# A change to a kernel

A Trainium2 kernel in raw Bass. Each change is traced through the code before it is run; then its result is given, and at the end why.

## The inputs

From the reference program:

~~~python
kernel_name = 'mk_perceiver_d2_seqx_r2_81bd69'
~~~

The reference program's inputs, by name, type and shape:

~~~text
x: float32 [4, 128, 512]
ctx_1024: float32 [4, 2048, 512]
mask_BxS2_bk0: bool [4, 2048]
L0_xattn_Wq: float32 [512, 512]
L0_xattn_bq: float32 [512]
L0_xattn_Wk: float32 [512, 512]
L0_xattn_bk: float32 [512]
L0_xattn_Wv: float32 [512, 512]
L0_xattn_bv: float32 [512]
L0_xattn_Wo: float32 [512, 512]
L0_xattn_bo: float32 [512]
L0_attn_mask: bool [1024, 1024]
L0_attn_Wq: float32 [512, 512]
L0_attn_bq: float32 [512]
L0_attn_Wk: float32 [512, 512]
L0_attn_bk: float32 [512]
L0_attn_Wv: float32 [512, 512]
L0_attn_bv: float32 [512]
L0_attn_Wo: float32 [512, 512]
L0_attn_bo: float32 [512]
L0_ffn_clip_x: float32 [1]
L0_ffn_clip_down: float32 [1]
L0_ffn_w_gate: float32 [1408, 512]
L0_ffn_w_up: float32 [1408, 512]
L0_ffn_w_down: float32 [512, 1408]
L1_xattn_ln_x_g: float32 [512]
L1_xattn_ln_x_b: float32 [512]
L1_xattn_ln_l_g: float32 [512]
L1_xattn_ln_l_b: float32 [512]
L1_xattn_Wq: float32 [512, 1024]
L1_xattn_Wkv: float32 [512, 2048]
L1_xattn_Wout: float32 [1024, 512]
L1_xattn_ln_o_g: float32 [512]
L1_xattn_ln_o_b: float32 [512]
L1_attn_W_qkv: float32 [1536, 512]
L1_attn_b_qkv: float32 [1536]
L1_ffn_w1: float32 [512, 2048]
L1_ffn_b1: float32 [2048]
L1_ffn_w2: float32 [2048, 512]
L1_ffn_b2: float32 [512]
~~~

## The kernel

This version passes the check below. Parts that the changes do not touch are left out, as marked.

~~~python
from contextlib import ExitStack
import concourse.bass as bass
from concourse import mybir
P = 128
B = 4
D = 512
KT = D // P
SKV = 2048
CH = 512
NCH = B * SKV // CH
H = 16
F0 = 1408
# ... lines 13 to 17 left out
X_SCALE = 16.0
W_SCALE = 64.0
UNSCALE = 1.0 / (X_SCALE * W_SCALE)
# ... lines 21 to 33 left out
def at_least(c, n):
    return c >= n if isinstance(c, int) else True
def before_last(c, n):
    return c + n < NCH if isinstance(c, int) else True
def batch_of(c):
    return c // (SKV // CH)
# ... lines 40 to 52 left out
def layer_norm(nc, g, name, src, z, zT=None, affine=None, after=None):
    with ExitStack() as ctx:
# ... lines 55 to 60 left out
        with nc.Block() as block:
# ... lines 62 to 88 left out
            def _(act):
                act.wait_ge(var_done, 1)
                nc.scalar.activation(std[:], veps[:], ACT.Sqrt).then_inc(std_done, 1)
                if zT is not None:
                    for k in (0, 1):
# ... lines 94 to 96 left out
                        else:
                            nc.scalar.activation(zT[:, k, :], g.PS[:, k, :], ACT.Identity,
                                                 bias=affine[1][:, k:k + 1], scale=affine[0][:, k:k + 1])\
# ... lines 100 to 132 left out
def add_product(nc, g, name, aT, w_dram, tiles, bias_dram=None):
    with ExitStack() as ctx:
        m = Memory(nc, ctx, name)
        w, bias = m.sb("w", [P, tiles, D]), m.sb("bias", [P, D])
        w_in, bias_in = m.sem("w_in"), m.sem("bias_in")
        product, based, added = m.sem("product"), m.sem("based"), m.sem("added")
        with nc.Block() as block:
            @block.sync
            def _(sp):
                if bias_dram is not None:
                    sp.dma_start(bias[:], bias_dram.broadcast_to([P, D])).then_inc(bias_in, 16)
# ... lines 144 to 153 left out
            def _(dve):
                if bias_dram is not None:
                    dve.wait_ge(bias_in, 16)
                    for b in range(B):
                        nc.vector.tensor_tensor(g.x[:, b, :], g.x[:, b, :], bias[:], ALU.add).then_inc(based, 1)
# ... lines 159 to 163 left out
def split_weights(nc, g, name, jobs):
    with ExitStack() as ctx:
# ... lines 166 to 170 left out
        with nc.Block() as block:
# ... lines 172 to 178 left out
            def _(act):
                for i, (w, hi, lo) in enumerate(jobs):
                    act.wait_ge(loaded[i % 2], 16 * (i // 2 + 1))
                    nc.scalar.activation(hi, raw[:, i % 2, 0:hi.shape[1]], ACT.Copy, scale=W_SCALE)\
# ... lines 183 to 189 left out
def context_attention_0(nc, g, d):
    DH, HG, W = D // H, 4, 33
    UNITS = 8
    S0, J0, O0 = 0, 4, 6
    with ExitStack() as ctx:
# ... lines 195 to 203 left out
        with ExitStack() as sub:
# ... lines 205 to 211 left out
            with nc.Block() as block:
# ... lines 213 to 232 left out
                def _(act):
                    act.wait_ge(scaled, 1)
                    for f in range(KT):
                        act.wait_ge(product, f + 1)
                        nc.scalar.activation(qf[:, f, :], g.PS[:, f, :], ACT.Identity, bias=bqs[:, f:f + 1],
                                             scale=DH ** -0.5).then_inc(q_done, 1)
                    act.wait_ge(cleared, 2)
                    act.wait_ge(q_done, KT)
                    for f in range(KT):
                        for h in range(HG):
                            r = slice(h * DH, (h + 1) * DH)
                            nc.scalar.copy(q_hi[r, :, f, h * P:(h + 1) * P],
                                           qf[r, f, :].rearrange("p (b n) -> p b n", b=B)).then_inc(hi_done, 1)
                @block.vector
                def _(dve):
                    dve.wait_ge(loaded, 48)
                    nc.vector.tensor_scalar(bqs[:], bq[:], DH ** -0.5, None, ALU.mult).then_inc(scaled, 1)
                    for f in range(KT):
                        for h in range(HG):
                            r = slice(h * DH, (h + 1) * DH)
                            dve.wait_ge(hi_done, f * HG + h + 1)
                            nc.vector.tensor_tensor(q_lo[r, :, f, h * P:(h + 1) * P],
                                                    qf[r, f, :].rearrange("p (b n) -> p b n", b=B),
                                                    q_hi[r, :, f, h * P:(h + 1) * P], ALU.subtract)\
                                .then_inc(lo_done, 1)
        with ExitStack() as sub:
            s = Memory(nc, sub, "a0c")
            cf = [s.sb(f"cf{i}", [P, KT * CH]) for i in range(2)]
            c_hi = [s.sb(f"c_hi{i}", [P, KT, CH], F16) for i in range(2)]
            c_lo = [s.sb(f"c_lo{i}", [P, KT, CH], F16) for i in range(2)]
            kf = s.sb("kf", [P, KT, CH])
            k_hi = [s.sb(f"k_hi{i}", [P, KT, CH], F16) for i in range(2)]
            k_lo = [s.sb(f"k_lo{i}", [P, KT, CH], F16) for i in range(2)]
            v_hi = [s.sb(f"v_hi{i}", [P, CH // P, H, W], F16) for i in range(2)]
            v_lo = [s.sb(f"v_lo{i}", [P, CH // P, H, W], F16) for i in range(2)]
            r = s.sb("r", [P, 4, 2 * BANK])
            p_hi, p_lo = s.sb("p_hi", [P, 4, 2 * BANK], F16), s.sb("p_lo", [P, 4, 2 * BANK], F16)
            loaded = [s.sem("loaded0"), s.sem("loaded1")]
            ones_set, c_hi_done, c_lo_done = s.sem("ones_set"), s.sem("c_hi_done"), s.sem("c_lo_done")
            k_product, v_product = s.sem("k_product"), s.sem("v_product")
            kf_done, k_hi_done, k_lo_done = s.sem("kf_done"), s.sem("k_hi_done"), s.sem("k_lo_done")
            v_hi_done, v_lo_done = s.sem("v_hi_done"), s.sem("v_lo_done")
            scores, neg_done, ln_done, exp_done = s.sem("scores"), s.sem("neg_done"), s.sem("ln_done"), s.sem("exp_done")
            p_done, p_hi_done, p_lo_done = s.sem("p_done"), s.sem("p_hi_done"), s.sem("p_lo_done")
            outputs, acc_done, passed = s.sem("outputs"), s.sem("acc_done"), s.sem("passed")
            def whole(chunk, eng, fori=True):
                chunk(0, 0)
                chunk(1, 1)
                with eng.Fori(1, NCH // 2 - 1) as i:
                    chunk(i * 2, 0)
# ... lines 283 to 294 stand in the diff
                    whole(load, sp)
                @block.gpsimd
# ... lines 297 to 308 stand in the diff
                        if at_least(c, 2):
                            pool.wait_ge(scores, UNITS * (c - 1))
                        gate()
                        nc.gpsimd.tensor_scalar(k_hi[e][:, f, :], kf[:, f, :], 1.0, 0.0, ALU.mult, ALU.add)\
                            .then_inc(k_hi_done, 1)
# ... lines 314 to 323 stand in the diff
                                key_hi(c + 1, 1 - e, u - 1)
                            pool.wait_ge(p_done, UNITS * c + u + 1)
                            if at_least(c, 1) or u >= 4:
                                pool.wait_ge(outputs, UNITS * c + u - 3)
# ... lines 328 to 335 stand in the diff
                    def key_f32(c, e, f):
                        act.wait_ge(k_product, 4 * c + f + 1)
                        if at_least(c, 1):
                            act.wait_ge(k_hi_done, 4 * (c - 1) + f + 1)
                            act.wait_ge(k_lo_done, 4 * (c - 1) + f + 1)
                        nc.scalar.activation(kf[:, f, :], g.PS[:, J0 + f % 2, :], ACT.Identity,
                                             bias=bk[:, f:f + 1], scale=UNSCALE).then_inc(kf_done, 1)
                    def value_hi(c, e, t):
                        act.wait_ge(v_product, 4 * c + t + 1)
                        if at_least(c, 2):
                            act.wait_ge(outputs, UNITS * (c - 1))
                        nc.scalar.activation(v_hi[e][:, t, :, 0:DH], g.PS[:, J0 + t % 2, :], ACT.Copy,
                                             scale=UNSCALE).then_inc(v_hi_done, 1)
                    def evacuate(c, e, n):
                        key_f32(c, e, n) if n < 4 else value_hi(c, e, n - 4)
                    nc.scalar.preload_act_table_set(LN_EXP_SET)
                    for n in range(8):
# ... lines 353 to 363 stand in the diff
                        if before_last(c, 1):
                            evacuate(c + 1, 1 - e, UNITS - 1)
# ... lines 366 to 375 stand in the diff
                            dve.wait_ge(k_hi_done, 4 * c + n + 1)
                            nc.vector.tensor_tensor(k_lo[e][:, n, :], kf[:, n, :], k_hi[e][:, n, :], ALU.subtract)\
                                .then_inc(k_lo_done, 1)
                        else:
                            t = n - 4
                            dve.wait_ge(v_hi_done, 4 * c + t + 1)
                            nc.vector.scalar_tensor_tensor(
# ... lines 383 to 391 stand in the diff
                                                       in1=r[:, u % 4, :], op0=ALU.max, op1=ALU.add)\
                            .then_inc(p_done, 1)
                    def p_low(c, u):
                        dve.wait_ge(p_hi_done, UNITS * c + u + 1)
                        nc.vector.tensor_tensor(p_lo[:, u % 4, :], r[:, u % 4, :], p_hi[:, u % 4, :], ALU.subtract)\
                            .then_inc(p_lo_done, 1)
                    def accumulate(c):
                        for half in range(2):
                            dve.wait_ge(outputs, UNITS * c + 7 + half)
                            a = acc[:, bass.ds(batch_of(c), 1), 8 * half:8 * half + 8, :]\
# ... lines 402 to 418 stand in the diff
                                add_positive(c - 1, UNITS - 1)
                            if u >= 2:
                                p_low(c, u - 2)
                            elif at_least(c, 1):
# ... lines 423 to 432 stand in the diff
                    add_positive(NCH - 1, UNITS - 1)
                    p_low(NCH - 1, UNITS - 2)
                    p_low(NCH - 1, UNITS - 1)
                    accumulate(NCH - 1)
                @block.tensor
# ... lines 438 to 444 stand in the diff
                            pe.wait_ge(v_lo_done, 4 * c)
                        if 2 <= n <= 5:
                            pe.wait_ge(kf_done, 4 * c + n - 1)
                        if n >= 6:
                            pe.wait_ge(v_lo_done, 4 * c + n - 5)
                        out = g.PS[:, J0 + n % 2, :]
                        step = 0
                        for i, j in ((0, 0), (0, 1), (1, 0)):
                            for k in range(KT):
                                x = (c_hi, c_lo)[j][e]
                                if n < 4:
                                    mm = nc.tensor.matmul(out, wk[i][:, k, n * P:(n + 1) * P], x[:, k, :],
                                                          start=(step == 0), stop=(step == 11))
                                else:
                                    t = n - 4
                                    mm = nc.tensor.matmul(out, x[:, k, t * P:(t + 1) * P], wv[i][:, k, :],
                                                          start=(step == 0), stop=(step == 11))
                                step += 1
                        mm.then_inc(k_product if n < 4 else v_product, 1)
                    def score(c, e, u):
                        if u == 0:
                            pe.wait_ge(k_lo_done, 4 * c + 4)
                        if at_least(c, 1) or u >= 2:
                            pe.wait_ge(p_done, UNITS * c + u - 1)
                        t, half = u // 2, u % 2
                        for f in (2 * half, 2 * half + 1):
                            out = g.PS[:, S0 + 2 * (u % 2) + f % 2, :]
                            for step, (k, q) in enumerate(((k_hi, q_hi), (k_hi, q_lo), (k_lo, q_hi))):
                                qb = q[:, bass.ds(batch_of(c), 1), f, :].rearrange("p a n -> p (a n)")
                                mm = nc.tensor.matmul(out, k[e][:, f, t * P:(t + 1) * P], qb,
                                                      start=(step == 0), stop=(step == 2))
                        mm.then_inc(scores, 1)
                    def output(c, e, u):
                        t, half = u // 2, u % 2
                        if u == 0:
                            pe.wait_ge(v_lo_done, 4 * c + 4)
                        if u < 2 and at_least(c, 1):
                            pe.wait_ge(acc_done, 2 * (c - 1) + half + 1)
                        pe.wait_ge(p_lo_done, UNITS * c + u + 1)
                        for h in range(8):
                            out = g.PS[:, O0 + half, h * W:(h + 1) * W]
                            for step, (p, v) in enumerate(((p_hi, v_hi), (p_lo, v_hi), (p_hi, v_lo))):
                                mm = nc.tensor.matmul(out, p[:, u % 4, h * P:(h + 1) * P],
                                                      v[e][:, t, 8 * half + h, :],
                                                      start=(u < 2 and h == 0 and step == 0),
# ... lines 490 to 496 left out
                    def chunk(c, e):
                        for u in range(UNITS):
                            score(c, e, u)
                            if before_last(c, 1):
# ... lines 501 to 531 left out
def linear_attention_0(nc, g, d):
    DH, HG, W = D // H, 4, 33
    with ExitStack() as ctx:
# ... lines 535 to 537 left out
        with ExitStack() as sub:
# ... lines 539 to 542 left out
            bias, bv = s.sb("bias", [P, 2, KT]), s.sb("bv", [P, D])
            ex, pos = s.sb("ex", [P, 2 * KT, D]), s.sb("pos", [P, 2 * KT, D])
            w_in = [s.sem(f"w_in{i}") for i in range(3)]
            product, neg_done, exp_done, pos_done, phi_done = s.sem("product"), s.sem("neg_done"), s.sem("exp_done"), s.sem("pos_done"), s.sem("phi_done")
            cleared, v_done = s.sem("cleared"), s.sem("v_done")
            with nc.Block() as block:
                @block.sync
                def _(sp):
                    sp.dma_start(bias[:, 0, :], d["L0a_bq"]).then_inc(w_in[0], 16)
                    sp.dma_start(bias[:, 1, :], d["L0a_bk"]).then_inc(w_in[1], 16)
# ... lines 553 to 576 left out
                def _(act):
                    for n in range(2 * KT):
                        act.wait_ge(neg_done, n + 1)
                        nc.scalar.activation(ex[:, n, :], ex[:, n, :], ACT.Exp).then_inc(exp_done, 1)
                @block.vector
                def _(dve):
                    def both_signs(n):
                        y_bias = bias[:, n // KT, n % KT:n % KT + 1]
                        dve.wait_ge(product, n + 1)
                        dve.wait_ge(w_in[n // KT], 32)
                        nc.vector.tensor_scalar(ex[:, n, :], g.PS[:, n, :], y_bias, 0.0, ALU.add, ALU.min)\
                            .then_inc(neg_done, 1)
# ... lines 589 to 615 left out
        with ExitStack() as sub:
# ... lines 617 to 619 left out
            tri_in, scores, masked = s.sem("tri_in"), s.sem("scores"), s.sem("masked")
# ... lines 621 to 623 left out
            with nc.Block() as block:
# ... lines 625 to 628 left out
                def _(pe):
                    def score(n):
# ... lines 631 to 633 left out
                        nc.tensor.matmul(g.PS[:, n % 4, :], k[:, f, b * P:(b + 1) * P], q[:, b, f, :],
                                         start=True, stop=True).then_inc(scores, 1)
# ... lines 636 to 652 left out
                def _(dve):
# ... lines 654 to 668 left out
                    for n in range(B * KT):
                        dve.wait_ge(scores, n + 1)
# ... lines 671 to 681 left out
def quantised_weights(nc, g, d, q, scales):
    with ExitStack() as ctx:
# ... lines 684 to 692 left out
        before = {"w_gate": 0, "w_up": FT0, "w_down": 2 * FT0}
        with nc.Block() as block:
# ... lines 695 to 718 left out
            def _(act):
                for j, name in enumerate(names):
# ... lines 721 to 723 left out
                    for i in range(n):
# ... lines 725 to 727 left out
                        nc.scalar.activation(o[:, i, :], w[:, i, :], ACT.Copy, bias=-ROUND).then_inc(int_done, 1)
# ... lines 729 to 750 left out
def quantised_ffn_0(nc, g, d):
    with ExitStack() as ctx:
# ... lines 753 to 774 left out
        with nc.Block() as block:
# ... lines 776 to 787 left out
            def _(act):
                act.wait_ge(clip_in, 32)
                nc.scalar.activation(cexp[:], clip[:], ACT.Exp, scale=-1.0).then_inc(clip_exp, 1)
# ... lines 791 to 794 left out
                for i in range(FT0):
# ... lines 796 to 798 left out
                    nc.scalar.activation(sil[:, i % 2, :], g.PS[:, i % 4, :], ACT.Silu, scale=sgx[:, i:i + 1])\
                        .then_inc(sil_done, 1)
                for i in range(FT0):
                    act.wait_ge(hc_done, i + 1)
                    nc.scalar.activation(hq[:, i, :], hT[:, i, :], ACT.Copy, bias=-ROUND).then_inc(hq_done, 1)
# ... lines 804 to 898 left out
def context_attention_1(nc, g, d):
    HF, DH, W = 2, 64, 65
    FT = H // HF
    NT = CH // P
    UNITS = 16
    GQ = 4
    RING, S0, O0 = 3, 3, 5
# ... lines 906 to 916 left out
    with ExitStack() as ctx:
# ... lines 918 to 922 left out
        x_hi = [m_.sb(f"x_hi{i}", [P, KT, CH], F16) for i in range(2)]
        x_lo = [m_.sb(f"x_lo{i}", [P, KT, CH], F16) for i in range(2)]
# ... lines 925 to 929 left out
        with ExitStack() as sub:
            s = Memory(nc, sub, "a1q")
            lT = s.sb("lT", [P, KT, D])
            with ExitStack() as sub2:
# ... lines 934 to 938 left out
                with nc.Block() as block:
# ... lines 940 to 948 left out
                    def _(dve):
                        nc.vector.memset(negones[:], -1.0).then_inc(made, 1)
                        dve.wait_ge(loaded, 80)
                        nc.vector.tensor_scalar(gx[:], cols[:, 0, :], X_SCALE, None, ALU.mult).then_inc(made, 1)
                        nc.vector.tensor_scalar(bx[:], cols[:, 1, :], X_SCALE, None, ALU.mult).then_inc(made, 1)
# ... lines 954 to 960 left out
            with nc.Block() as block:
# ... lines 962 to 965 left out
                def _(pool):
                    nc.gpsimd.memset(q_hi[:], 0.0).then_inc(cleared, 1)
                    nc.gpsimd.memset(q_lo[:], 0.0).then_inc(cleared, 1)
                    nc.gpsimd.tensor_scalar(x_hi[1][:], lT[:], X_SCALE, 0.0, ALU.mult, ALU.add).then_inc(x_hi_done, 1)
# ... lines 970 to 978 left out
                def _(act):
                    act.wait_ge(cleared, 2)
                    for f in range(FT):
                        act.wait_ge(product, f + 1)
                        nc.scalar.activation(qf[:, f, :], g.PS[:, f, :], ACT.Copy, scale=DH ** -0.5)\
# ... lines 984 to 990 left out
                def _(dve):
# ... lines 992 to 1000 left out
                    nc.vector.scalar_tensor_tensor(out=x_lo[1][:].rearrange("p k n -> p (k n)"),
                                                   in0=lT[:].rearrange("p k n -> p (k n)"), scalar=X_SCALE,
# ... lines 1003 to 1021 left out
        with ExitStack() as sub:
            s = Memory(nc, sub, "a1c")
            cf = s.sb("cf", [P, NT, D])
            mask8 = [s.sb(f"mask8{i}", [P, CH], U8) for i in range(2)]
            maskr, junk = s.sb("maskr", [P, CH], BF16), s.sb("junk", [P, CH], BF16)
            xf = s.sb("xf", [P, 2, CH])
            k_hi = [s.sb(f"k_hi{i}", [P, FT, CH], F16) for i in range(2)]
            k_lo = [s.sb(f"k_lo{i}", [P, FT, CH], F16) for i in range(2)]
# ... lines 1030 to 1059 left out
            with ExitStack() as sub2:
# ... lines 1061 to 1065 left out
                diag_done, scores, exp_done = s2.sem("diag_done"), s2.sem("scores"), s2.sem("exp_done")
                p_hi_done, p_lo_done, outputs, acc_done = (s2.sem("p_hi_done"), s2.sem("p_lo_done"), s2.sem("outputs"),
                                                          s2.sem("acc_done"))
                with nc.Block() as block:
# ... lines 1070 to 1081 left out
                    def _(pe):
# ... lines 1083 to 1092 left out
                        for b in range(B):
# ... lines 1094 to 1103 left out
                            for gq in range(GQ):
# ... lines 1105 to 1107 left out
                                scores_t(pe, 1, lambda q, f: q[:, b, f, :], b, gq, 2 + n % 3).then_inc(scores, 1)
                            if b >= 1:
                                pe.wait_ge(acc_done, 3 * b)
                            for gq in range(GQ):
                                n = GQ * b + gq
                                pe.wait_ge(p_lo_done, n + 1)
                                outputs_of(1, b, gq, n, True, True).then_inc(outputs, 1)
                    @block.scalar
                    def _(act):
                        nc.scalar.preload_act_table_set(LN_EXP_SET)
                        for f in range(8):
                            act.wait_ge(k_product, f + 1)
                            nc.scalar.activation(k_hi[1][:, f, :], g.PS[:, f % RING, :], ACT.Copy, scale=UNSCALE)\
                                .then_inc(k_hi_done, 1)
                        for n in range(8):
                            act.wait_ge(v_product, n + 1)
                            nc.scalar.activation(v_hi[1][:, n // 2, 8 * (n % 2):8 * (n % 2) + 8, 0:DH],
                                                 g.PS[:, (8 + n) % RING, :].rearrange("p (h n) -> p h n", h=8),
                                                 ACT.Copy, scale=UNSCALE).then_inc(v_hi_done, 1)
                        for n in range(B * GQ):
                            act.wait_ge(scores, n + 1)
                            if n >= 2:
                                act.wait_ge(p_lo_done, n - 1)
                            nc.scalar.activation(pf[:, n % 2, :], g.PS[:, 2 + n % 3, :], ACT.Exp).then_inc(exp_done, 1)
                    @block.vector
                    def _(dve):
# ... lines 1134 to 1144 left out
                        for b in range(B):
# ... lines 1146 to 1159 left out
                            if b >= 1:
                                dve.wait_ge(scores, GQ * b)
# ... lines 1162 to 1165 left out
                            for gq in range(GQ):
                                n = GQ * b + gq
                                dve.wait_ge(p_hi_done, n + 1)
                                nc.vector.tensor_tensor(p_lo[:, n % 4, :], pf[:, n % 2, :], p_hi[:, n % 4, :],
                                                        ALU.subtract).then_inc(p_lo_done, 1)
# ... lines 1171 to 1178 left out
            stats_done, aggr_done, var_done, ln_done, y0_done = (s.sem(n) for n in (
                "stats_done", "aggr_done", "var_done", "ln_done", "y0_done"))
# ... lines 1181 to 1187 left out
            scores, exp_done, p_hi_done, p_lo_done = s.sem("scores"), s.sem("exp_done"), s.sem("p_hi_done"), s.sem("p_lo_done")
# ... lines 1189 to 1198 left out
            with nc.Block() as block:
                @block.sync
                def _(sp):
                    def load(c, e):
# ... lines 1203 to 1205 left out
                        sp.dma_start(cf[:].rearrange("p t n -> p (t n)"), d["ctx"][c] if isinstance(c, int)
# ... lines 1207 to 1213 left out
                        sp.dma_start(mask8[e][:], row.broadcast_to([P, CH])).then_inc(mask_in[e], 16)
                    whole(load, sp)
                @block.gpsimd
                def _(pool):
                    def gate():
                        pool.sem_inc(passed, 1)
                    def normalise(c):
                        pool.wait_ge(newton, 5 * (c + 1))
                        gate()
                        for t in range(NT):
                            nc.gpsimd.tensor_scalar(cf[:, t, :], cf[:, t, :], rstd[:, t:t + 1], nmr[:, t:t + 1],
                                                    ALU.mult, ALU.add).then_inc(z_done, 1)
                    def context_hi(c, e, k):
                        pool.wait_ge(x_done, 4 * c + k + 1)
                        if at_least(c, 2):
                            pool.wait_ge(v_product, 8 * (c - 1))
                        gate()
                        nc.gpsimd.tensor_scalar(x_hi[e][:, k, :], xf[:, k % 2, :], 1.0, 0.0, ALU.mult, ALU.add)\
                            .then_inc(x_hi_done, 1)
# ... lines 1233 to 1240 left out
                    for k in range(KT):
                        context_hi(0, 0, k)
                    mask_row(0, 0)
                    normalise(1)
                    for k in range(KT):
                        context_hi(1, 1, k)
                    mask_row(1, 1)
                    def chunk(c, e):
                        for v in range(UNITS):
# ... lines 1250 to 1255 left out
                            if before_last(c, 2) and v == 9:
                                normalise(c + 2)
                            if before_last(c, 2) and v == 11:
                                mask_row(c + 2, e)
                            if before_last(c, 2) and v >= 13:
                                context_hi(c + 2, e, v - 13)
                        if before_last(c, 2):
                            context_hi(c + 2, e, KT - 1)
                    whole(chunk, pool)
                @block.scalar
                def _(act):
                    def context_f32(c, k):
                        act.wait_ge(turned, 4 * c + k + 1)
                        if at_least(c, 1) or k >= 2:
                            act.wait_ge(x_lo_done, 4 * c + k - 1)
                        bank = S0 + k if first(c) else ring_bank("turn", k)
                        nc.scalar.activation(xf[:, k % 2, :], g.PS[:, bank, :], ACT.Identity,
                                             bias=bx[:, k:k + 1], scale=gx[:, k:k + 1]).then_inc(x_done, 1)
                    def evacuate(c, e, n):
                        if n < 8:
                            act.wait_ge(k_product, 8 * c + n + 1)
                            if at_least(c, 2):
                                act.wait_ge(scores, UNITS * (c - 1))
                            nc.scalar.activation(k_hi[e][:, n, :], g.PS[:, ring_bank("keys", n), :], ACT.Copy, scale=UNSCALE)\
                                .then_inc(k_hi_done, 1)
                        else:
                            n -= 8
                            act.wait_ge(v_product, 8 * c + n + 1)
                            if at_least(c, 2):
                                act.wait_ge(outputs, UNITS * (c - 1))
                            nc.scalar.activation(v_hi[e][:, n // 2, 8 * (n % 2):8 * (n % 2) + 8, 0:DH],
                                                 g.PS[:, ring_bank("values", n), :].rearrange("p (h n) -> p h n", h=8),
                                                 ACT.Copy, scale=UNSCALE).then_inc(v_hi_done, 1)
                    def inverse_root(c):
                        act.wait_ge(var_done, c + 1)
                        nc.scalar.activation(lnv[:], veps[:], ACT.Ln).then_inc(ln_done, 1)
                        act.wait_ge(ln_done, c + 1)
                        nc.scalar.activation(y0[:], lnv[:], ACT.Exp, scale=-0.5).then_inc(y0_done, 1)
                    def shrink(c, e):
                        act.wait_ge(drop_done, GQ * (c + 1))
                        nc.scalar.activation(alpha[:, e, :], drop[:], ACT.Exp).then_inc(alpha_done, 1)
                    nc.scalar.preload_act_table_set(LN_EXP_SET)
                    inverse_root(0)
                    for k in range(KT):
                        context_f32(0, k)
                    inverse_root(1)
                    for n in range(UNITS):
                        evacuate(0, 0, n)
                        if n >= UNITS - KT:
                            context_f32(1, n - (UNITS - KT))
                    shrink(0, 0)
                    def chunk(c, e):
# ... lines 1308 to 1313 stand in the diff
                            act.sem_inc(act_passed, 1)
                            nc.scalar.activation(pf[:, v % 2, :], g.PS[:, S0 + v % 2, :], ACT.Exp,
                                                 bias=maskc[:, bass.ds(c * NT + v // 4, 1)]).then_inc(exp_done, 1)
                            if before_last(c, 2) and v == 8:
# ... lines 1318 to 1325 stand in the diff
                            context_f32(c + 2, KT - 1)
                    whole(chunk, act)
                @block.vector
                def _(dve):
                    def moments(c, t):
                        if t == 0:
                            dve.wait_ge(loaded, 16 * (c + 1))
                        if at_least(c, 1):
                            dve.wait_ge(aggr_done, NT * (c - 1) + t + 1)
                        nc.vector.bn_stats(stats[:, t, :], cf[:, t, :]).then_inc(stats_done, 1)
                        if t < NT - 1:
                            return
                        for t in range(NT):
                            dve.wait_ge(stats_done, NT * c + t + 1)
                            if at_least(c, 1):
                                dve.wait_ge(newton, 5 * c)
                            dve.sem_inc(dve_passed, 1)
                            nc.vector.bn_aggr(mv[:, t, :], stats[:, t, :]).then_inc(aggr_done, 1)
                        dve.wait_ge(aggr_done, NT * (c + 1))
                        nc.vector.tensor_scalar(veps[:], mv[:, :, 1], EPS, None, ALU.add).then_inc(var_done, 1)
                    def newton_step(c):
                        dve.wait_ge(y0_done, c + 1)
                        if at_least(c, 1):
                            dve.wait_ge(z_done, NT * c)
                        nc.vector.tensor_tensor(t1[:], veps[:], y0[:], ALU.mult).then_inc(newton, 1)
                        dve.wait_ge(newton, 5 * c + 1)
                        nc.vector.tensor_tensor(t2[:], t1[:], y0[:], ALU.mult).then_inc(newton, 1)
                        dve.wait_ge(newton, 5 * c + 2)
                        nc.vector.tensor_scalar(t3[:], t2[:], -0.5, 1.5, ALU.mult, ALU.add).then_inc(newton, 1)
                        dve.wait_ge(newton, 5 * c + 3)
                        nc.vector.tensor_tensor(rstd[:], y0[:], t3[:], ALU.mult).then_inc(newton, 1)
                        dve.wait_ge(newton, 5 * c + 4)
                        nc.vector.scalar_tensor_tensor(out=nmr[:], in0=mv[:, :, 0], scalar=-1.0, in1=rstd[:],
                                                       op0=ALU.mult, op1=ALU.mult).then_inc(newton, 1)
                    def context_lo(c, e, k):
                        dve.wait_ge(x_hi_done, 4 * c + k + 1)
                        nc.vector.tensor_tensor(x_lo[e][:, k, :], xf[:, k % 2, :], x_hi[e][:, k, :], ALU.subtract)\
                            .then_inc(x_lo_done, 1)
                    def split_lo(c, e, n):
                        if n < 8:
                            dve.wait_ge(k_hi_done, 8 * c + n + 1)
                            nc.vector.scalar_tensor_tensor(out=k_lo[e][:, n, :], in0=g.PS[:, ring_bank("keys", n), :],
                                                           scalar=UNSCALE, in1=k_hi[e][:, n, :], op0=ALU.mult,
                                                           op1=ALU.subtract).then_inc(k_lo_done, 1)
                        else:
                            n -= 8
                            dve.wait_ge(v_hi_done, 8 * c + n + 1)
                            at = (slice(None), n // 2, slice(8 * (n % 2), 8 * (n % 2) + 8), slice(0, DH))
                            nc.vector.scalar_tensor_tensor(
                                out=v_lo[e][at],
                                in0=g.PS[:, ring_bank("values", n), :].rearrange("p (h n) -> p h n", h=8),
                                scalar=UNSCALE, in1=v_hi[e][at], op0=ALU.mult, op1=ALU.subtract).then_inc(v_lo_done, 1)
# ... lines 1378 to 1390 left out
                    def new_top(c, e, gq):
# ... lines 1392 to 1402 left out
                        if at_least(c, 2):
                            dve.wait_ge(scores, UNITS * (c - 1))
# ... lines 1405 to 1411 left out
                    def p_low(c, v):
                        dve.wait_ge(p_hi_done, UNITS * c + v + 1)
                        nc.vector.tensor_tensor(p_lo[:, v % 4, :], pf[:, v % 2, :], p_hi[:, v % 4, :], ALU.subtract)\
                            .then_inc(p_lo_done, 1)
# ... lines 1416 to 1434 left out
                    for k in range(KT):
                        context_lo(0, 0, k)
# ... lines 1437 to 1439 left out
                    for n in range(UNITS):
                        split_lo(0, 0, n)
# ... lines 1442 to 1445 left out
                        if n >= UNITS - KT:
                            context_lo(1, 1, n - (UNITS - KT))
                    def chunk(c, e):
                        if at_least(c, 1):
                            p_low(c - 1, UNITS - 1)
                        for v in range(UNITS):
                            if before_last(c, 1) and v >= 1:
                                split_lo(c + 1, 1 - e, v - 1)
# ... lines 1454 to 1459 left out
                            if before_last(c, 1) and 3 <= v < FT + 3:
# ... lines 1461 to 1463 left out
                            if before_last(c, 2) and v in (1, 2, 5, 7):
                                moments(c + 2, (1, 2, 5, 7).index(v))
                            if before_last(c, 2) and v == 8:
                                newton_step(c + 2)
                            if before_last(c, 2) and v >= 13:
                                context_lo(c + 2, e, v - 13)
                        if before_last(c, 1):
                            split_lo(c + 1, 1 - e, UNITS - 1)
                        if before_last(c, 2):
                            context_lo(c + 2, e, KT - 1)
# ... lines 1474 to 1478 left out
                def _(pe):
                    def freed(c, kind, n):
# ... lines 1481 to 1485 left out
                        if RING_ORDER[i][0] == "turn" and not before_last(c, 1):
# ... lines 1487 to 1496 left out
                    def turn(c, k):
                        if first(c):
                            bank = S0 + k
# ... lines 1500 to 1504 left out
                        for t in range(NT):
                            mm = nc.tensor.transpose(g.PS[:, bank, t * P:(t + 1) * P],
                                                     cf[:, t, k * P:(k + 1) * P], g.ident[:])
                        mm.then_inc(turned, 1)
                    def project(c, e, v):
# ... lines 1510 to 1525 left out
                        if v >= UNITS - KT and before_last(c, 1):
                            turn(c + 1, v - (UNITS - KT))
                    def score(c, e, v):
# ... lines 1529 to 1533 left out
                        scores_t(pe, e, lambda q, f: q[:, bass.ds(batch_of(c), 1), f, :].rearrange("p a n -> p (a n)"),
                                 v // 4, v % 4, S0 + v % 2).then_inc(scores, 1)
                    def output(c, e, v):
# ... lines 1537 to 1540 left out
                        pe.wait_ge(p_lo_done, UNITS * c + v + 1)
# ... lines 1542 to 1547 left out
                    def chunk(c, e):
                        for v in range(UNITS):
                            score(c, e, v)
                            if v == LAG and before_last(c, 1):
# ... lines 1552 to 1556 left out
                            if v != LAG and before_last(c, 1):
# ... lines 1558 to 1609 left out
def self_attention_1(nc, g, d):
    DH, HG, W = D // H, 4, 33
    with ExitStack() as ctx:
        m = Memory(nc, ctx, "s1")
        qT, kd, v = m.sb("qT", [P, KT, D]), m.sb("kd", [P, B, KT, HG * P]), m.sb("v", [P, B, H, W])
        with ExitStack() as sub:
# ... lines 1616 to 1618 left out
            w, bias = s.sb("w", [P, KT, 3 * D]), s.sb("bias", [P, 3 * D])
# ... lines 1620 to 1643 left out
            with nc.Block() as block:
                @block.sync
                def _(sp):
                    sp.dma_start(w[:].rearrange("p k n -> p (k n)"), d["L1a_wT"]).then_inc(w_in, 16)
                    sp.dma_start(bias[:], d["L1a_b"].broadcast_to([P, 3 * D])).then_inc(w_in, 16)
# ... lines 1649 to 1682 left out
                def _(act):
                    for f in range(KT):
                        act.wait_ge(turned, f + 1)
                        nc.scalar.activation(qT[:, f, :], g.PS[:, f, :], ACT.Copy, scale=DH ** -0.5).then_inc(q_out, 1)
                @block.vector
                def _(dve):
                    dve.wait_ge(w_in, 64)
                    dve.wait_ge(cleared, 2)
                    for b in range(B):
                        for i in range(3):
                            dve.wait_ge(product, 3 * b + i + 1)
                            bank, bi = g.PS[:, (3 * b + i) % 6, :], bias[:, i * D:(i + 1) * D]
# ... lines 1695 to 1709 left out
        with ExitStack() as sub:
# ... lines 1711 to 1714 left out
            scores, top_done, less_done, exp_done = (s.sem(n) for n in ("scores", "top_done", "less_done", "exp_done"))
            turned, copied, outputs, rec_done, y_done, x_done = (s.sem(n) for n in (
                "turned", "copied", "outputs", "rec_done", "y_done", "x_done"))
            with nc.Block() as block:
                @block.tensor
                def _(pe):
                    def score(n):
# ... lines 1722 to 1724 left out
                        nc.tensor.matmul(g.PS[:, n % 3, :], qT[:, f, b * P:(b + 1) * P], kd[:, b, f, :],
                                         start=True, stop=True).then_inc(scores, 1)
# ... lines 1727 to 1764 left out
                def _(dve):
# ... lines 1766 to 1779 left out
                    for n in range(N + 5):
                        if n < N:
                            bank = g.PS[:, n % 3, :].rearrange("p (h n) -> p h n", h=HG)
                            dve.wait_ge(scores, n + 1)
# ... lines 1784 to 1792 left out
def fixed_point_ffn_1(nc, g, d):
    ONE = 256.0
    with ExitStack() as ctx:
# ... lines 1796 to 1810 left out
        with nc.Block() as block:
# ... lines 1812 to 1842 left out
            def _(act):
                act.wait_ge(based, 3)
                def first(f):
# ... lines 1846 to 1848 left out
                    nc.scalar.activation(u[:, f % R, :], g.PS[:, f % 4, :], ACT.Identity, bias=b1s[:, f:f + 1],
                                         scale=ONE).then_inc(u_done, 1)
                def ends(f):
# ... lines 1852 to 1854 left out
                    nc.scalar.activation(g0[:, f % R, :], k[:, f % R, :], ACT.Gelu, scale=0.25).then_inc(g0_done, 1)
                    nc.scalar.activation(g1[:, f % R, :], k[:, f % R, :], ACT.Gelu, scale=0.25, bias=quarter[:, 0:1])\
                        .then_inc(g1_done, 1)
                def last(f):
                    act.wait_ge(y4_done, f + 1)
                    nc.scalar.activation(g0[:, f % R, :], g0[:, f % R, :], ACT.Copy, scale=4.0, bias=ROUND)\
# ... lines 1861 to 1927 left out
        g.PS = ctx.enter_context(nc.psum_tensor("PS", [P, 8, BANK], F32))
# ... lines 1929 to 1951 left out
def laid_out(inputs):
# ... lines 1953 to 1966 left out
    d = {
# ... lines 1968 to 1972 left out
        "ctxT": np.ascontiguousarray(ctx.reshape(NCH, CH, KT, P).transpose(0, 3, 2, 1).reshape(NCH, P, KT * CH)),
        "ctx": np.ascontiguousarray(ctx.reshape(NCH, CH // P, P, D).transpose(0, 2, 1, 3).reshape(NCH, P, KT * CH)),
        "maskrow": np.ascontiguousarray(a["mask_BxS2_bk0"].reshape(NCH, 1, CH)),
        "maskcol": np.ascontiguousarray(a["mask_BxS2_bk0"].reshape(NCH * CH // P, P).T),
# ... lines 1977 to 2010 left out
~~~

## The check

Each version is built for the chip and then run in the instruction-level simulator with its race detector on. The run must end, and the outputs must be finite and agree with the reference within bounds. A version can fail by a data race, a semaphore race, a deadlock, NaN or inf, wrong values, a read of memory that it has not written, or a refusal by the build. The simulator fills memory that was never written with NaN and refuses most reads of bytes that still belong to an earlier tile.

## Change 1, to the kernel above

~~~diff
--- before.py
+++ after.py
@@ -283,12 +283,15 @@
                     chunk(i * 2 + 1, 1)
                 chunk(NCH - 2, 0)
                 chunk(NCH - 1, 1)
+            def bank_pair(u):
+                s0 = S0 + 2 * (u % 2)
+                return g.PS[:, s0:s0 + 2, :].rearrange("p a n -> p (a n)")
             with nc.Block() as block:
                 @block.sync
                 def _(sp):
                     def load(c, e):
                         if at_least(c, 2):
-                            sp.wait_ge(c_lo_done, c - 1)
+                            sp.wait_ge(c_lo_done, KT * (c - 1))
                         sp.dma_start(cf[e][:], d["ctxT"][c] if isinstance(c, int)
                                      else d["ctxT"][bass.ds(c, 1)].rearrange("a p n -> (a p) n"))\
                             .then_inc(loaded[e], 16)
@@ -297,12 +300,12 @@
                 def _(pool):
                     def gate():
                         pool.sem_inc(passed, 1)
-                    def context_hi(c, e):
+                    def context_hi(c, e, k):
                         pool.wait_ge(loaded[e], 16 * (c // 2 + 1))
                         if at_least(c, 2):
                             pool.wait_ge(v_product, 4 * (c - 1))
                         gate()
-                        nc.gpsimd.tensor_scalar(c_hi[e][:].rearrange("p k n -> p (k n)"), cf[e][:], X_SCALE, 0.0,
+                        nc.gpsimd.tensor_scalar(c_hi[e][:, k, :], cf[e][:, k * CH:(k + 1) * CH], X_SCALE, 0.0,
                                                 ALU.mult, ALU.add).then_inc(c_hi_done, 1)
                     def key_hi(c, e, f):
                         pool.wait_ge(kf_done, 4 * c + f + 1)
@@ -314,10 +317,12 @@
                     for e in range(2):
                         nc.gpsimd.memset(v_hi[e][:, :, :, W - 1:W], 1.0).then_inc(ones_set, 1)
                         nc.gpsimd.memset(v_lo[e][:, :, :, W - 1:W], 0.0).then_inc(ones_set, 1)
-                    context_hi(0, 0)
-                    context_hi(1, 1)
+                    for k in range(KT):
+                        context_hi(0, 0, k)
                     for f in range(KT):
                         key_hi(0, 0, f)
+                    for k in range(KT):
+                        context_hi(1, 1, k)
                     def chunk(c, e):
                         for u in range(UNITS):
                             if before_last(c, 1) and 1 <= u <= KT:
@@ -328,8 +333,8 @@
                             gate()
                             nc.gpsimd.tensor_scalar(p_hi[:, u % 4, :], r[:, u % 4, :], 1.0, 0.0, ALU.mult, ALU.add)\
                                 .then_inc(p_hi_done, 1)
-                            if before_last(c, 2) and u == 5:
-                                context_hi(c + 2, e)
+                            if before_last(c, 2) and u >= 4:
+                                context_hi(c + 2, e, u - 4)
                     whole(chunk, pool)
                 @block.scalar
                 def _(act):
@@ -353,11 +358,16 @@
                         evacuate(0, 0, n)
                     def chunk(c, e):
                         for u in range(UNITS):
-                            act.wait_ge(neg_done, UNITS * c + u + 1)
-                            nc.scalar.activation(r[:, u % 4, :], r[:, u % 4, :], ACT.Ln, bias=1.0, scale=-1.0)\
-                                .then_inc(ln_done, 1)
                             if before_last(c, 1) and u >= 1:
                                 evacuate(c + 1, 1 - e, u - 1)
+                            act.wait_ge(scores, UNITS * c + u + 1)
+                            if at_least(c, 1) or u >= 4:
+                                act.wait_ge(p_lo_done, UNITS * c + u - 3)
+                            nc.scalar.activation(r[:, u % 4, :], bank_pair(u), ACT.Relu, scale=-1.0)\
+                                .then_inc(neg_done, 1)
+                            act.wait_ge(neg_done, UNITS * c + u + 1)
+                            nc.scalar.activation(r[:, u % 4, :], r[:, u % 4, :], ACT.Ln, bias=1.0)\
+                                .then_inc(ln_done, 1)
                             act.wait_ge(ln_done, UNITS * c + u + 1)
                             nc.scalar.activation(r[:, u % 4, :], r[:, u % 4, :], ACT.Exp, scale=-1.0)\
                                 .then_inc(exp_done, 1)
@@ -366,10 +376,10 @@
                     whole(chunk, act)
                 @block.vector
                 def _(dve):
-                    def context_lo(c, e):
-                        dve.wait_ge(c_hi_done, c + 1)
-                        nc.vector.scalar_tensor_tensor(out=c_lo[e][:].rearrange("p k n -> p (k n)"), in0=cf[e][:],
-                                                       scalar=X_SCALE, in1=c_hi[e][:].rearrange("p k n -> p (k n)"),
+                    def context_lo(c, e, k):
+                        dve.wait_ge(c_hi_done, KT * c + k + 1)
+                        nc.vector.scalar_tensor_tensor(out=c_lo[e][:, k, :], in0=cf[e][:, k * CH:(k + 1) * CH],
+                                                       scalar=X_SCALE, in1=c_hi[e][:, k, :],
                                                        op0=ALU.mult, op1=ALU.subtract).then_inc(c_lo_done, 1)
                     def split_lo(c, e, n):
                         if n < 4:
@@ -383,9 +393,6 @@
                                 out=v_lo[e][:, t, :, 0:DH],
                                 in0=g.PS[:, J0 + t % 2, :].rearrange("p (h n) -> p h n", h=H), scalar=UNSCALE,
                                 in1=v_hi[e][:, t, :, 0:DH], op0=ALU.mult, op1=ALU.subtract).then_inc(v_lo_done, 1)
-                    def bank_pair(u):
-                        s0 = S0 + 2 * (u % 2)
-                        return g.PS[:, s0:s0 + 2, :].rearrange("p a n -> p (a n)")
                     def add_positive(c, u):
                         dve.wait_ge(exp_done, UNITS * c + u + 1)
                         nc.vector.scalar_tensor_tensor(out=r[:, u % 4, :], in0=bank_pair(u), scalar=0.0,
@@ -402,17 +409,16 @@
                                 .rearrange("p a h n -> p (a h n)")
                             nc.vector.tensor_tensor(a, g.PS[:, O0 + half, 0:8 * W], a, ALU.add)\
                                 .then_inc(acc_done, 1)
-                    context_lo(0, 0)
-                    context_lo(1, 1)
+                    for k in range(KT):
+                        context_lo(0, 0, k)
                     for n in range(8):
                         split_lo(0, 0, n)
+                    for k in range(KT):
+                        context_lo(1, 1, k)
                     def chunk(c, e):
                         for u in range(UNITS):
-                            dve.wait_ge(scores, UNITS * c + u + 1)
-                            if at_least(c, 1) or u >= 4:
-                                dve.wait_ge(p_lo_done, UNITS * c + u - 3)
-                            nc.vector.tensor_scalar(r[:, u % 4, :], bank_pair(u), 0.0, None, ALU.min)\
-                                .then_inc(neg_done, 1)
+                            if before_last(c, 1) and u >= 1:
+                                split_lo(c + 1, 1 - e, u - 1)
                             if u >= 1:
                                 add_positive(c, u - 1)
                             elif at_least(c, 1):
@@ -423,10 +429,8 @@
                                 p_low(c - 1, UNITS - 2 + u)
                             if u == 2 and at_least(c, 1):
                                 accumulate(c - 1)
-                            if before_last(c, 1) and u >= 1:
-                                split_lo(c + 1, 1 - e, u - 1)
-                            if before_last(c, 2) and u == 6:
-                                context_lo(c + 2, e)
+                            if before_last(c, 2) and u >= 4:
+                                context_lo(c + 2, e, u - 4)
                         if before_last(c, 1):
                             split_lo(c + 1, 1 - e, UNITS - 1)
                     whole(chunk, dve)
@@ -438,7 +442,7 @@
                 def _(pe):
                     def project(c, e, n):
                         if n == 0:
-                            pe.wait_ge(c_lo_done, c + 1)
+                            pe.wait_ge(c_lo_done, KT * (c + 1))
                         if n == 0 and at_least(c, 1):
                             pe.wait_ge(v_lo_done, 4 * c - 1)
                         if n == 1 and at_least(c, 1):
@@ -1308,6 +1312,8 @@
                         for v in range(UNITS):
                             if before_last(c, 1) and v >= 1:
                                 evacuate(c + 1, 1 - e, v - 1)
+                            if before_last(c, 2) and v >= 13:
+                                context_f32(c + 2, v - 13)
                             act.wait_ge(scores, UNITS * c + v + 1)
                             if at_least(c, 1) or v >= 2:
                                 act.wait_ge(p_lo_done, UNITS * c + v - 1)
@@ -1318,8 +1324,6 @@
                                 inverse_root(c + 2)
                             if before_last(c, 1) and v == 11:
                                 shrink(c + 1, 1 - e)
-                            if before_last(c, 2) and v >= 13:
-                                context_f32(c + 2, v - 13)
                         if before_last(c, 1):
                             evacuate(c + 1, 1 - e, 15)
                         if before_last(c, 2):
~~~

### Trace

1. The diff, hunk by hunk.
 - `bank_pair` moves from the vector block to the enclosing scope. It covers PSUM banks 0-1 or 2-3.
 - `load` waits `c_lo_done` at `KT * (c - 1)`.
 - Pool: `context_hi` becomes four slices per chunk, touching `c_hi`, `cf`, `c_hi_done`. In the prologue chunk 1's slices follow `key_hi(0, ...)`. In the loop they run at u = 4..7.
 - Scalar: the negative part moves here as `ACT.Relu, scale=-1.0` into `r`, incrementing `neg_done`. Ln loses `scale=-1.0`. `evacuate` moves to the head of the unit.
 - Vector: `context_lo` is sliced. The `ALU.min` instruction and its waits on `scores` and `p_lo_done` go. `split_lo` moves from the end of the unit to its head.
 - Tensor: `project` waits `KT * (c + 1)`.
 - `context_attention_1`: `context_f32` moves ahead of the Exp of the same v.

2. Arithmetic of the new scalar chain. The old r was min(s,0), then Ln(1 - r). The new r is relu(-s) = -min(s,0), then Ln(1 + r). These agree, and Exp with scale -1 and `add_positive` are unchanged. Does Relu need another table than `LN_EXP_SET`? The Trainium skill's page "ScalarE: Activation LUTs" says that cheap functions such as relu sit in every set. The operand is PSUM fp32 of 1024 elements, which ScalarE may read. This closes.

3. Slice counts. `c_lo_done` gains 4 per chunk. `load(2)` waits 4*1 = 4, which is chunk 0 done. `project(0)` waits 4 and `project(1)` waits 8. `context_lo(1,1,3)` waits `c_hi_done` 8, the last of the eight prologue slices. `cf[e][:, k * CH:(k + 1) * CH]` stays within KT * CH columns. The counts close.

4. Reuse of `r` and the score banks. Relu of unit 4 in chunk 0 waits `p_lo_done` 8*0+4-3 = 1, so unit 0's `p_low` has read slot 0. Relu(u) precedes Ln(u) through `neg_done`, Exp(u) through `ln_done`, and `add_positive(u)` through `exp_done`. `score(u+2)` waits `p_done` at u+1, hence after `add_positive(u)`. The vector engine lost its `scores` wait, but `exp_done` carries it, since the scalar engine waited `scores` first. Relu(u) and `add_positive(u-1)` use opposite bank pairs. No conflict here.

5. Prologue order. Pool runs four `context_hi(0,0,k)`, then `key_hi(0,0,f)`, then four `context_hi(1,1,k)`. Vector runs `context_lo(0,0,k)`, then `split_lo(0,0,0..7)`, then `context_lo(1,1,k)`. `split_lo(0,0,n)` for n < 4 waits `k_hi_done` n+1, supplied by `key_hi(0,0,n)`, which needs only `kf_done`. So `k_hi_done` ends the prologue at 4. Chunk 1's slices need no result from a later vector instruction. The tensor engine's own prologue is left out, but nothing printed makes a cycle here.

6. The moved `split_lo` in the vector loop: what must precede its wait? Chunk 0, vector queue:
 - u = 0: `u >= 1` is false, and `at_least(0, 1)` is false, so no `add_positive` and no `p_low` is issued.
 - u = 1: first comes `split_lo(c + 1, 1 - e, u - 1)` = `split_lo(1, 1, 0)`. Its wait is `dve.wait_ge(k_hi_done, 4 * c + n + 1)` = 4*1+0+1 = 5.
 - Only after it in the queue: `add_positive(c, u - 1)` = `add_positive(0, 0)`, which carries `.then_inc(p_done, 1)`.
 
7. Who raises `k_hi_done` to 5? Only `key_hi` increments it in the printed lines, and the fifth call is `key_hi(1, 1, 0)`. In the Pool loop it stands under `if before_last(c, 1) and 1 <= u <= KT:`, so it is issued at u = 1 of chunk 0.
 Before that, Pool's u = 0 trip runs `pool.wait_ge(p_done, UNITS * c + u + 1)` = 1.
 `p_done` reaches 1 through `add_positive(0, 0)` alone, since that is its only printed increment.

8. Could anything let one side pass? The prologue's `key_hi(0, 0, f)` gives exactly 4 increments, one short of 5. No `add_positive` precedes the chunk loop, so `p_done` is 0. The waits sit in each engine's own instruction stream, and the Trainium skill's page "PSUM — Partial Sum Buffer" states that the VectorE and GpSimdE queues are strict FIFO; neither wait can be passed over. The guard `before_last(0, 1)` holds since NCH = 16. So the cycle is:
 - vector: `split_lo(1,1,0)` waits `k_hi_done` >= 5, ahead of `add_positive(0,0)`;
 - Pool: waits `p_done` >= 1, ahead of `key_hi(1,1,0)`.
 Neither moves, on any schedule. In the old order `add_positive(0,0)` preceded `split_lo(1,1,0)` in the same trip, so Pool could go on. The cycle is new.

9. How far do the others get? Scalar runs Relu, Ln and Exp of unit 0, so `exp_done` reaches 1. At u = 1 it runs `evacuate(1,1,0)`, given the product, which raises `kf_done`, and Relu(1) can follow. At unit 2 the tensor engine's `score` waits `p_done` >= 1 and stops. These engines only fall idle behind the cycle.

10. Remaining place: `context_attention_1`. `context_f32(c+2, v-13)` now precedes Exp(v). At v = 15, k = 2, it waits `x_lo_done` 4(c+2)+1, from `context_lo(c+2, e, 0)` at vector v = 13. That needs `context_hi` of Pool v = 13, after `context_f32(c+2, 0)`. At k = 0 and 1 of the loop the wait counts chunk c+1's slices. The `turned` producer lies partly in left-out lines. The first attention block stops long before this is reached.

11. Weighing. The arithmetic, slice counts and `r` reuse close. The vector/Pool cycle of steps 6 to 8 is certain in chunk 0 and is met before any output exists. No race was found in the prologue or unit 0. The forecast is a deadlock: vector at `k_hi_done` >= 5 and Pool at `p_done` >= 1.

Verdict before the run: it deadlocks (chance of passing: 2 in 100).

### Result

The version deadlocked.

~~~text
DeadlockException: Deadlock detected!
simulate(): machine quiescent with 55 timeline(s) still parked — deadlock:
  core 0 I-1417: parked on SemWait { wait: SyncWait { sync_type: semaphore, id: 128, ant_name: Some("a0c_k_hi_done"), wait_mode: sem_ge_imm, wait_value: Some(5), wait_reg: None }, receive_overhead_ns: 7 }
  core 0 I-16537: parked on SemWait { wait: SyncWait { sync_type: semaphore, id: 124, ant_name: Some("a0c_c_lo_done"), wait_mode: sem_ge_reg, wait_value: None, wait_reg: Some("SP_tmp_315") }, receive_overhead_ns: 0 }
  core 0 I-2006: parked on SemWait { wait: SyncWait { sync_type: semaphore, id: 136, ant_name: Some("a0c_p_done"), wait_mode: sem_ge_imm, wait_value: Some(1), wait_reg: None }, receive_overhead_ns: 29 }
[cut]
~~~

## Trying a fix

Steps 6 to 8 found it: I-1417 is the vector wait on `a0c_k_hi_done` >= 5, and I-2006 is a wait on `a0c_p_done` >= 1, which Pool and the tensor engine's `score` both await; the rest is cut. The same slip: vector's `context_lo` at u = 4 precedes `add_positive(c, 4)`, which Pool's `context_hi` at u = 4 needs.

~~~diff
--- before.py
+++ after.py
@@ -334,6 +334,6 @@
                             nc.gpsimd.tensor_scalar(p_hi[:, u % 4, :], r[:, u % 4, :], 1.0, 0.0, ALU.mult, ALU.add)\
                                 .then_inc(p_hi_done, 1)
-                            if before_last(c, 2) and u >= 4:
-                                context_hi(c + 2, e, u - 4)
+                            if before_last(c, 2) and 3 <= u < KT + 3:
+                                context_hi(c + 2, e, u - 3)
                     whole(chunk, pool)
                 @block.scalar
@@ -418,6 +418,4 @@
                     def chunk(c, e):
                         for u in range(UNITS):
-                            if before_last(c, 1) and u >= 1:
-                                split_lo(c + 1, 1 - e, u - 1)
                             if u >= 1:
                                 add_positive(c, u - 1)
@@ -430,4 +428,6 @@
                             if u == 2 and at_least(c, 1):
                                 accumulate(c - 1)
+                            if before_last(c, 1) and u >= 1:
+                                split_lo(c + 1, 1 - e, u - 1)
                             if before_last(c, 2) and u >= 4:
                                 context_lo(c + 2, e, u - 4)
~~~

`add_positive(0, 0)` now precedes `split_lo(1, 1, 0)`, so Pool reaches `key_hi(1, 1, 0)`. Pool's context slices run at u = 3 to 6, each needing `p_done` only up to `add_positive(c, u)`, which vector issues at u + 1 ahead of the matching `context_lo`. Four slices per chunk remain. The risk is a fault in left-out tensor lines or in `context_attention_1`, which the deadlock kept from running; it is moderate. Chance of passing: 84 in 100.

The patched version passed the check.

The message also prints a third parked wait, I-16537, the SP engine's in `load` on `a0c_c_lo_done`; it stands behind the cycle and is no part of it. The run confirms that the patched version ends with outputs within bounds; it was not run on a chip. The patch cures both cycles and adds no wait. It gives up the move of `split_lo` to the head of the unit and puts it back where it stood; Pool's slices run one unit earlier, at u = 3 to 6. The `context_hi` hunk was not run alone, so its need rests on the code.

## Why change 1 failed

An increment must not be queued behind a wait whose producer itself waits for that increment. The rule comes from the code's own waits, with the Trainium skill's strict FIFO for VectorE and GpSimdE queues. Before the change `add_positive` came ahead of `split_lo` in every trip that issues both.

The same rule decides the second cycle, which the run did not reach. In the failing version the vector engine at u = 4 of chunk 0 runs `context_lo(2, 0, 0)`, whose wait on `c_hi_done` is 4*2+0+1 = 9, and the prologue gives 8. Pool's `context_hi(2, 0, 0)` stands behind its wait for `p_done` 5, and that increment is `add_positive(0, 4)`, at vector u = 5. Before the change Pool ran `context_hi` at u = 5 and the vector engine ran `context_lo` at u = 6, after `add_positive(c, 5)`.

A chip would hang likewise, since the cycles lie in the instruction streams; not run.

The trace in hindsight. The trace's forecast of a deadlock was right. Steps 6 to 8 decided it, and both awaited values are those in the message. The trace missed the second cycle: it counted the slices of `context_hi` and `context_lo` in step 3 without setting their new places at u = 4 against Pool's wait on `p_done`. Step 5 left the tensor engine's prologue open as left out, and step 10 left part of the `turned` producer open; the deadlock comes before the second attention block, so the failing run does not test `context_f32`. The patched version still has that move, since the repair does not touch it, and it passed. The arithmetic of Relu and Ln, and the slice counts, likewise stand unchanged in the patched version.

To carry over. When a change moves a wait earlier in one engine's stream, list the increments that it now precedes and check whether the producer of the awaited value waits for one of them, directly or through further engines, in any trip. Do the same for each instruction that is cut into slices and spread over other trips.
